# A change to a kernel

A Trainium2 kernel in raw Bass. Each change is traced through the code before it is run; then its result is given, and at the end why.

## The inputs

From the reference program:

~~~python
kernel_name = 'mk_cond_resid_d4_seqx_r2_3679d4'
~~~

The reference program's inputs, by name, type and shape:

~~~text
x: float32 [2, 2048, 512]
condB_zX: float32 [2]
condB_zY: float32 [2]
condB_zR: float32 [2]
itok_B_0_3: int32 [2]
itok_B_0_30: int32 [2]
itok_B_0_2: int32 [2]
L1_cond_lora_A: float32 [4, 16, 512]
L1_cond_lora_B: float32 [4, 512, 16]
L1_cond_lang_embed: float32 [4, 512]
L2_cond_W: float32 [32, 512, 512]
L2_cond_b: float32 [32, 512]
L3_cond_W1: float32 [512, 128]
L3_cond_b1: float32 [128]
L3_cond_v: float32 [128]
~~~

## The kernel

This version passes the check below. Parts that the changes do not touch are left out, as marked.

~~~python
from contextlib import ExitStack
import numpy as np
import concourse.bass as bass
from concourse import mybir
F32 = mybir.dt.float32
F32R = mybir.dt.float32r
I32 = mybir.dt.int32
ALU = mybir.AluOpType
ACT = mybir.ActivationFunctionType
AX_X = mybir.AxisListType.X
P = 128
NEG = -1.0e30
def fused_layers(nc, x, z_x, z_y, z_r, lang_ids, cat_ids, prompt_ids, lora_a, lora_b, lang_embed,
                 cat_w, cat_b, w1, b1, v, out):
    BATCH, S, D = x.shape
    RANK = lora_a.shape[1]
    ATT = w1.shape[1]
    KC = D // P
    T = 4
    ROWS = P * T
    GROUPS = S // ROWS
    NG = BATCH * GROUPS
    NBLK = S // P
    NHALF = T // 2
    assert (KC, NBLK, RANK, ATT) == (4, 16, 16, P) and T == KC
    with ExitStack() as ctx:
        def sb(name, shape, dt=F32):
            return ctx.enter_context(nc.sbuf_tensor(name, shape, dt))
        def sem(name):
# ... lines 30 to 36 stand in the diff
        row_no = sb("row_no", [P, NBLK], I32)
        row_nof = sb("row_nof", [P, NBLK])
        zs = sb("zs", [P, 3, BATCH])
        coef = sb("coef", [P, 2, BATCH])
        pid_i = sb("pid_i", [P, BATCH], I32)
# ... lines 42 to 46 left out
        count = sb("count", [P, BATCH, NBLK])
# ... lines 48 to 53 left out
        diagb = sb("diagb", [NBLK, NBLK])
# ... lines 55 to 61 stand in the diff
        e_lo = sb("e_lo", [P, NBLK], F32R)
        bmb = sb("bmb", [P, NBLK])
        zc = sb("zc", [P, NBLK])
        rz = sb("rz", [P, BATCH, NBLK])
# ... lines 66 to 68 left out
        at = [(nc.sbuf_base + 63) // 64 * 64]
# ... lines 70 to 74 left out
        def over(name, shape, dt, where, end):
            assert where + int(np.prod(shape[1:])) * 4 <= end
            return nc.alloc_sbuf_tensor_at(name, shape, dt, offset=where)
        (y0, y_at), (y1, _) = [sb_at(f"y{i}", [P, T + 2, D + 2]) for i in range(2)]
        y = [y0, y1]
        quad = [sb_at(f"quad{i}", [P, NHALF, D])[0] for i in range(2)]
        lap, _ = sb_at("lap", [P, NHALF, D])
        (x1a, x1_at), (x1b, _) = [sb_at(f"x1_{i}", [P, NHALF, D]) for i in range(2)]
        x1 = [x1a, x1b]
        (xh0, xt0_at), (xl0, _) = sb_at("xt_hi0", [P, KC, ROWS], F32R), sb_at("xt_lo0", [P, KC, ROWS], F32R)
        (xh1, xt1_at), (xl1, _) = sb_at("xt_hi1", [P, KC, ROWS], F32R), sb_at("xt_lo1", [P, KC, ROWS], F32R)
        xt_hi, xt_lo = [xh0, xh1], [xl0, xl1]
        xt_end = at[0]
        g_hi, g_lo, gw_hi, gw_lo, g_at = [], [], [], [], []
# ... lines 89 to 94 left out
        a_st, _ = sb_at("a_st", [P, D], F32R)
        b_st, _ = sb_at("b_st", [P, D], F32R)
        g_end = at[0]
        w1_sb, _ = sb_at("w1_sb", [P, KC, ATT])
        c_st = [sb_at(f"c_st{b}", [64, D], F32R)[0] for b in range(BATCH)]
# ... lines 100 to 106 stand in the diff
        a_raw = [x3[:, 20 + b, :] for b in range(BATCH)]
# ... lines 108 to 110 left out
        vec_rows = x3[0:BATCH * KC + 2, 17, 128:256]
        pool_tmp = x3[:, 17, 256:384]
        below, above = x3[:, 16, 0:P], x3[:, 16, P:2 * P]
        sel_f = x3[:, 16, 2 * P:4 * P].rearrange("p (i m) -> p i m", i=2)
        cbias = [x3[:, 14 + b, :] for b in range(BATCH)]
# ... lines 116 to 123 left out
        ot = [ot_all[:, i, :] for i in range(4)]
# ... lines 125 to 134 stand in the diff
        ph1 = over("ph1", [P, NBLK, P], F32R, g_at[1], g_end)
        pl1 = over("pl1", [P, NBLK, P], F32R, g_at[1] + 4 * row, g_end)
        us1 = over("us1", [P, NBLK, P], F32R, g_at[1] + 8 * row, g_end)
        ph, pl, us = [ph0, ph1], [pl0, pl1], [us0, us1]
        banks = [ctx.enter_context(nc.psum_tensor(f"bank{i}", [P, 512], F32)) for i in range(8)]
        main_ps, pre_ps, tr_ps, sc_ps, misc = banks[0:3], banks[3], banks[4:6], banks[6], banks[7]
        nm_ps = [misc, tr_ps[1]]
        z_ps = tr_ps[0]
        sum_ps = pre_ps
# ... lines 144 to 151 stand in the diff
        out_stored = [sem(f"out_stored{i}") for i in range(4)]
        pool_step = sem("pool_step")
        zeroed = sem("zeroed")
        consts_made = sem("consts_made")
        masks_made = sem("masks_made")
        pads_made = sem("pads_made")
        dve_step = sem("dve_step")
# ... lines 159 to 175 left out
        piece_hi = sem("piece_hi")
        piece_dve = sem("piece_dve")
        piece_act = sem("piece_act")
        g_split = sem("g_split")
        soft_pe = sem("soft_pe")
        soft_dve = sem("soft_dve")
        e_made = sem("e_made")
        e_split = sem("e_split")
        ew_made = sem("ew_made")
# ... lines 185 to 192 stand in the diff
        xl_dve = sem("xl_dve")
        xl_pool = sem("xl_pool")
        sums_made = sem("sums_made")
        cs_hi = sem("cs_hi")
        cs_made = sem("cs_made")
# ... lines 198 to 204 stand in the diff
        def count_of(mine, upto):
            return sum(1 for m in range(upto + 1) if mine(m))
# ... lines 207 to 215 left out
        def low_by_pool(blk):
            return blk in POOL_LOWS
        def wait_low(eng, blk):
            if low_by_pool(blk):
# ... lines 220 to 232 stand in the diff
        def y_count(n):
            return 16 * sum(y_loads(m) for m in range(n % 2, n + 1, 2))
        def wait_low_buffer(eng, blk):
# ... lines 236 to 242 left out
            else:
                eng.wait_ge(main_made, T * NG)
        def low_part(eng, blk):
            q = blk % NBLK
# ... lines 247 to 252 stand in the diff
            def load_group(n):
# ... lines 254 to 284 left out
            def load_weights(b):
                cat = sp.value_load(idx[0:1, b:b + 1], min_val=0, max_val=cat_w.shape[0] - 1)
                lang = sp.value_load(idx[0:1, BATCH + b:BATCH + b + 1], min_val=0, max_val=lora_a.shape[0] - 1)
                if b:
                    wait_piece_read(sp, PIECES * (b - 1) + 9)
                    sp.wait_ge(g_split, (KC + 1) * b)
                sp.dma_start(wg, cat_w[bass.ds(cat, 1)].rearrange("a (c p) o -> p (a c) o", p=P)
                             ).then_inc(w_loaded[b], 16)
                sp.dma_start(b_raw[b], lora_b[bass.ds(lang, 1)].rearrange("a (c p) r -> p (a c) r", p=P)
                             ).then_inc(w_loaded[b], 16)
                if b == 0:
                    sp.wait_ge(zeroed, 1)
                for i in range(4):
                    sp.dma_start(a_raw[b][32 * i:32 * i + RANK, :],
                                 lora_a[bass.ds(lang, 1)].rearrange("a r d -> (a r) d")
                                 ).then_inc(w_loaded[b], 16)
                sp.dma_start(b_bc[b], cat_b[bass.ds(cat, 1)].to_broadcast([P, D])).then_inc(w_loaded[b], 16)
            def load_embed(b):
# ... lines 303 to 316 stand in the diff
            for n in range(4, NG):
                load_group(n)
        @block.gpsimd
        def _(pool):
            steps = [0]
            def step(ins):
                steps[0] += 1
                ins.then_inc(pool_step, 1)
            def link(ins):
                step(ins)
                pool.wait_ge(pool_step, steps[0])
# ... lines 328 to 335 left out
                                    base=0, pattern=[[-1, P]], channel_multiplier=1))
# ... lines 337 to 343 stand in the diff
                                 y[n % 2][:, 1:T + 1, 2:D:D - 3]).then_inc(pads_made, 1)
            pads(0)
            step(pool.memset(below, 0.0))
# ... lines 347 to 352 stand in the diff
            step(pool.affine_select(out=above, in_=above, compare_op=ALU.is_ge, fill=1.0,
                                    base=0, pattern=[[1, P]], channel_multiplier=-1))
            pads(1)
            step(pool.affine_select(out=rep[:].rearrange("q (a m) -> q a m", m=NBLK),
                                    in_=rep[:].rearrange("q (a m) -> q a m", m=NBLK),
                                    compare_op=ALU.not_equal, fill=1.0,
# ... lines 359 to 365 stand in the diff
            link(pool.tensor_tensor(kind[:, 2, :], kind[:, 0, :], kind[:, 1, :], ALU.add))
# ... lines 367 to 375 left out
            for b in range(BATCH):
                link(pool.tensor_scalar(count[:, b, :], row_nof[:], count_ab[:, 0, b:b + 1], count_ab[:, 1, b:b + 1],
                                        ALU.mult, ALU.add))
                for m, parts, w in ((mask[:, b, :], ((below, 0), (ident, 1), (above, 2)), P),
                                    (bm[:, b, :], ((below, 0), (ident, NEG), (above, 2)), n),
                                    (bmt[:, b, :], ((below, 2), (ident, NEG), (above, 0)), n)):
                    for i, (c, by) in enumerate(parts):
# ... lines 383 to 385 left out
                        if i:
# ... lines 387 to 416 stand in the diff
                    act.wait_ge(coef_made, 1)
                act.wait_ge(pads_made, n + 1)
                if n:
                    act.wait_ge(l0_step, 10 * (n - 1) + 5 * (h + 1))
                act.activation(quad[h][:], y[n % 2][:, 1 + NHALF * h:1 + NHALF * (h + 1), 1:D + 1],
                               ACT.Identity, bias=coef[:, 1, b:b + 1], scale=coef[:, 0, b:b + 1]
                               ).then_inc(quad_made, 1)
            def split_hi(n, c):
                act.wait_ge(transposed, KC * n + c + 1)
                if n >= 2:
                    act.wait_ge(main_made, T * (n - 1))
                act.activation(xt_hi[n % 2][:, c, :], tr_ps[c % 2][:], ACT.Copy).then_inc(hi_made, 1)
# ... lines 429 to 485 left out
            def high_part(blk):
# ... lines 487 to 489 left out
                if blk >= NBLK:
                    act.wait_ge(pooled, blk - NBLK + 1)
                wait_x3(act, blk)
                act.activation(xh[:, q, :], x3[:, blk, :], ACT.Copy).then_inc(xh_made, 1)
# ... lines 494 to 511 stand in the diff
                if b:
# ... lines 513 to 522 stand in the diff
                               ).then_inc(out_act, 1)
# ... lines 524 to 553 stand in the diff
                        for q in range(4 * k, 4 * k + 4):
# ... lines 555 to 578 stand in the diff
                end_block(q)
        @block.tensor
        def _(pe):
            def piece(b, i):
# ... lines 583 to 620 left out
            def turn_chunk(n, c):
                if c == 0:
                    pe.wait_ge(l0_step, 10 * (n + 1))
                k = KC * n + c
                if k >= 2:
                    pe.wait_ge(lo_made, k - 1)
                rows = tr_ps[c % 2][:].rearrange("d (p t) -> d t p", t=T)
                for t in range(T):
                    m = pe.transpose(rows[:, t, :], x1[t // NHALF][:, t % NHALF, c * P:(c + 1) * P], ident[:])
                m.then_inc(transposed, 1)
# ... lines 631 to 646 left out
            def main_block(n, k):
                b, i, blk = n // GROUPS, n % 2, T * n + k
# ... lines 649 to 660 stand in the diff
            def score_group(n):
                pe.wait_ge(tanh_made, n + 1)
                if n == GROUPS:
                    pe.wait_ge(soft_dve, 1)
# ... lines 665 to 668 left out
            def soft_turn(b):
# ... lines 670 to 672 left out
                pe.transpose(misc[0:NBLK, 0:P], sc[:, b, :], ident[:]).then_inc(soft_pe, 1)
            def soft_spread(b):
                pe.wait_ge(soft_dve, 3 * b + 2)
# ... lines 676 to 707 stand in the diff
                    pe.wait_ge(ew_made, 8 * (b + 1))
                    if b == 0:
                        pe.wait_ge(tanh_made, NG)
# ... lines 711 to 715 left out
# ... lines 716 to 738 stand in the diff
            piece(0, 0)
            for c in range(KC):
# ... lines 741 to 758 stand in the diff
# ... lines 759 to 761 left out
                    if n == NG - 2:
# ... lines 763 to 766 left out
                        elif k == 3:
# ... lines 768 to 796 stand in the diff
            def link(ins):
                chain[0] += 1
                ins.then_inc(dve_step, 1)
                dve.wait_ge(dve_step, chain[0])
# ... lines 801 to 809 left out
            def piece(b, i):
# ... lines 811 to 824 left out
                elif i == 11:
                    dve.wait_ge(piece_hi, 7 * b + 7)
# ... lines 827 to 839 stand in the diff
# ... lines 840 to 860 left out
            def split_lo(n, c):
                dve.wait_ge(hi_made, KC * n + c + 1)
                if n >= 2:
                    dve.wait_ge(main_made, T * (n - 1))
                dve.tensor_tensor(xt_lo[n % 2][:, c, :], tr_ps[c % 2][:], xt_hi[n % 2][:, c, :].bitcast(F32),
                                  ALU.subtract).then_inc(lo_made, 1)
            def soft_take(b):
                dve.wait_ge(score_made, GROUPS * (b + 1))
                dve.tensor_copy(sc[:, b, :], sc_ps[:, b * NBLK:(b + 1) * NBLK]).then_inc(soft_dve, 1)
            def soft_scan(b):
                dve.wait_ge(soft_pe, 3 * b + 1)
                if b == 0:
# ... lines 873 to 878 stand in the diff
                chain[0] += 1
                link(dve.tensor_tensor_scan(pmx[:, 1:P + 1], s16[:], s16[:], NEG, ALU.max, ALU.max))
                dve.tensor_scalar(diagb[:], ident[0:NBLK, 0:NBLK], pmx[:, P:P + 1], None, ALU.mult
                                  ).then_inc(dve_step, 1)
# ... lines 883 to 885 left out
            def soft_max(b):
# ... lines 887 to 892 left out
                link(dve.scalar_tensor_tensor(mrow[:], sfx[:, 1:P + 1], pen[0:NBLK, 2, b:b + 1], mrow[:],
                                              ALU.add, ALU.max))
# ... lines 895 to 910 stand in the diff
                if k >= 2:
                    dve.wait_ge(wt_lo, 2 * (k - 1))
                p = pu[:, j % 2, 0, :, :]
                for i in range(4):
                    dve.scalar_tensor_tensor(p[:, i, :], nm_ps[j % 2][:, i * P:(i + 1) * P],
                                             sc[:, b, 4 * j + i:4 * j + i + 1], mask[:, b, :], ALU.add, ALU.add)
# ... lines 917 to 933 stand in the diff
                dve.tensor_tensor(us[b][64:P, c, :], pu[64:P, j % 2, 1, :, :], us[b][64:P, c, :].bitcast(F32),
                                  ALU.subtract).then_inc(wt_lo, 1)
                dve.tensor_tensor(pl[b][:, c, :], pu[:, j % 2, 0, :, :], ph[b][:, c, :].bitcast(F32), ALU.subtract
                                  ).then_inc(wt_lo, 1)
            def sums_lo(b):
                dve.wait_ge(cs_hi, b + 1)
                for s in (32, 96):
                    m = dve.tensor_tensor(cs[s:s + 32, :], sum_ps[s:s + 32, :], cs[s:s + 32, :].bitcast(F32),
# ... lines 942 to 1001 stand in the diff
                        if k == 0:
                            soft_scan(0)
                        elif k == 1:
# ... lines 1005 to 1042 stand in the diff
                end_block(q)
        @block.sync
        def _(sp):
            for blk in range(BATCH * NBLK):
                b, q = divmod(blk, NBLK)
                wait_out(sp, blk)
                sp.dma_start(out[b, q * P:(q + 1) * P, :], ot[blk % 4]).then_inc(out_stored[blk % 4], 16)
# ... lines 1050 to 1055 stand in the diff
        "L1_cond_lora_B", "L1_cond_lang_embed", "L2_cond_W", "L2_cond_b", "L3_cond_W1", "L3_cond_b1", "L3_cond_v"]
def kernel(**inputs):
# ... lines 1058 to 1061 left out
    for name in _INS:
        a = np.ascontiguousarray(inputs[name])
        arrays[f"in_{name}"] = a
        args.append(nc.dram_tensor(f"in_{name}", a.shape, mybir.dt.from_np(a.dtype), kind="ExternalInput").ap())
    shape = tuple(inputs["x"].shape)
    args.append(nc.dram_tensor("out", shape, F32, kind="ExternalOutput").ap())
# ... lines 1068 to 1070 left out
~~~

## The check

Each version is built for the chip and then run in the instruction-level simulator with its race detector on. The run must end, and the outputs must be finite and agree with the reference within bounds. A version can fail by a data race, a semaphore race, a deadlock, NaN or inf, wrong values, a read of memory that it has not written, or a refusal by the build. The simulator fills memory that was never written with NaN and refuses most reads of bytes that still belong to an earlier tile.

## Change 1, to the kernel above

~~~diff
--- before.py
+++ after.py
@@ -30,7 +30,7 @@
             return ctx.enter_context(nc.semaphore(name))
         x3 = sb("x3", [P, BATCH * NBLK, D])
         ident = sb("ident", [P, P])
-        ident_r = sb("ident_r", [NBLK, NBLK], F32R)
+        pick = sb("pick", [32 + NBLK, NBLK], F32R)
         ones = sb("ones", [P, P])
         rep = sb("rep", [NBLK, P])
         sel = sb("sel", [P, 2, P], F32R)
@@ -55,7 +55,9 @@
         xb16 = sb("xb16", [NBLK, NBLK])
         tmp16 = sb("tmp16", [NBLK, NBLK])
         be = sb("be", [NBLK, 1])
-        zb = sb("zb", [NBLK, 1])
+        e_quad = sb("e_quad", [P, P])
+        zb = sb("zb", [P, BATCH, 2], F32R)
+        ones_r = sb("ones_r", [P, 2], F32R)
         esub = sb("esub", [P, NBLK])
         e_f = sb("e_f", [P, NBLK])
         e_hi = sb("e_hi", [P, NBLK], F32R)
@@ -100,7 +102,7 @@
         ct, _ = sb_at("ct", [P, KC])
         pbias, _ = sb_at("pbias", [P, BATCH])
         h_t, _ = sb_at("h_t", [P, ROWS])
-        assert at[0] <= nc.sbuf_usable_end, at[0]
+        assert at[0] <= nc.sbuf_usable_end, at[0] - nc.sbuf_usable_end
         wg = x3[:, 24:24 + KC, :]
         gt = x3[:, 28:28 + KC, :]
         l1w = [x3[:, 22 + b, :].rearrange("p (c m) -> p c m", c=KC) for b in range(BATCH)]
@@ -125,10 +127,10 @@
         spare = y_at + NBLK * row
         small = []
         for name, w, dt in (("s16", P, F32), ("pmx", P + 1, F32), ("sfx", P + 1, F32), ("mrow", P, F32),
-                            ("nmh", P, F32R), ("nml", P, F32R)):
-            small.append(over(name, [NBLK, w], dt, spare, x1_at))
+                            ("nm_st", P, F32R)):
+            small.append(over(name, [32 + NBLK if name == "nm_st" else NBLK, w], dt, spare, x1_at))
             spare += (w * 4 + 31) // 32 * 32
-        s16, pmx, sfx, mrow, nmh, nml = small
+        s16, pmx, sfx, mrow, nm_st = small
         cs = over("cs", [P, D], F32R, g_at[0] + 8 * row, g_at[1])
         us0 = over("us0", [P, NBLK, P], F32R, g_at[0], g_at[1])
         pu = over("pu", [P, 2, 2, 4, P], F32, g_at[0] + 4 * row, g_at[0] + 8 * row)
@@ -144,8 +146,10 @@
         def piece_bank(b, i):
             if b:
                 return misc
-            return [misc, main_ps[0], main_ps[1], main_ps[2]][i % 4] if i < 6 else [misc, sc_ps][i % 2]
+            return [misc, main_ps[1], main_ps[2], sc_ps][i % 4] if i < 6 else [misc, sc_ps][i % 2]
         idx_loaded = sem("idx_loaded")
+        zs_loaded = sem("zs_loaded")
+        vec_loaded = sem("vec_loaded")
         small_loaded = sem("small_loaded")
         w_loaded = [sem(f"w_loaded{b}") for b in range(BATCH)]
         y_loaded = [sem(f"y_loaded{i}") for i in range(2)]
@@ -185,8 +189,11 @@
         nm_made = sem("nm_made")
         arg_made = sem("arg_made")
         exp_made = sem("exp_made")
+        e_spread = sem("e_spread")
+        zb_hi = sem("zb_hi")
+        zb_made = sem("zb_made")
         z_made = sem("z_made")
-        diag_made = sem("diag_made")
+        rz_made = sem("rz_made")
         wt_hi = sem("wt_hi")
         wt_lo = sem("wt_lo")
         xh_made = sem("xh_made")
@@ -198,7 +205,8 @@
         pooled = sem("pooled")
         out_act = sem("out_act")
         out_dve = sem("out_dve")
-        N_SMALL = 7 + BATCH
+        out_pool = sem("out_pool")
+        N_VEC = BATCH + 2
         N_WLOAD = 7
         PIECES = 13
         BY_ACT = (6, 7, 8, 9, 10, 12)
@@ -220,13 +228,18 @@
                 eng.wait_ge(xl_pool, count_of(low_by_pool, blk))
             else:
                 eng.wait_ge(xl_dve, count_of(lambda m: not low_by_pool(m), blk))
-        def ends_on_dve(blk):
-            return blk % 2 == 1
+        def shared_end(blk):
+            return blk in SHARED_ENDS
+        def wait_bank_taken(eng, blk):
+            if shared_end(blk):
+                eng.wait_ge(out_act, count_of(shared_end, blk))
+            else:
+                eng.wait_ge(out_dve, count_of(lambda m: not shared_end(m), blk))
         def wait_out(eng, blk):
-            if ends_on_dve(blk):
-                eng.wait_ge(out_dve, count_of(ends_on_dve, blk))
+            if shared_end(blk):
+                eng.wait_ge(out_pool, count_of(shared_end, blk))
             else:
-                eng.wait_ge(out_act, count_of(lambda m: not ends_on_dve(m), blk))
+                eng.wait_ge(out_dve, count_of(lambda m: not shared_end(m), blk))
         def y_loads(n):
             g = n % GROUPS
             return (3 if g == 0 else 1) + (3 if g == GROUPS - 1 else 1) + 1
@@ -247,6 +260,8 @@
             wait_low_buffer(eng, blk)
             eng.wait_ge(xh_made, blk + 1)
             return eng.tensor_tensor(xl[q], x3[:, blk, :], xh[:, q, :].bitcast(F32), ALU.subtract)
+        def turn_at(n):
+            return {2: (0, 1), 3: (2, 3)} if n == 0 else {0: (0, 1), 1: (2, 3)}
         block = ctx.enter_context(nc.Block())
         @block.sync
         def _(sp):
@@ -303,14 +318,17 @@
                 lang = sp.value_load(idx[0:1, BATCH + b:BATCH + b + 1], min_val=0, max_val=lora_a.shape[0] - 1)
                 sp.dma_start(vec_rows[b * KC:(b + 1) * KC, :],
                              lang_embed[bass.ds(lang, 1)].rearrange("a (c p) -> (a c) p", p=P)
-                             ).then_inc(small_loaded, 16)
+                             ).then_inc(vec_loaded, 16)
             sp.dma_start(idx[0:1, 0:BATCH], cat_ids.rearrange("(a n) -> a n", a=1)).then_inc(idx_loaded, 16)
             sp.dma_start(idx[0:1, BATCH:2 * BATCH], lang_ids.rearrange("(a n) -> a n", a=1)).then_inc(idx_loaded, 16)
             load_group(0)
             sp.wait_ge(idx_loaded, 32)
-            load_weights(0)
             for b in range(BATCH):
                 load_embed(b)
+            load_weights(0)
+            sp.dma_start(pid_i[:], prompt_ids.rearrange("(a n) -> a n", a=1).to_broadcast([P, BATCH])
+                         ).then_inc(small_loaded, 16)
+            sp.dma_start(w1_sb[:], w1.rearrange("(c p) a -> p c a", p=P)).then_inc(small_loaded, 16)
             for n in range(1, 4):
                 load_group(n)
             load_weights(1)
@@ -337,7 +355,9 @@
             for i, at_row in ((0, RANK), (0, 32 + RANK), (1, 0), (1, 32)):
                 link(pool.affine_select(out=sel_f[:, i, :], in_=sel_f[:, i, :], compare_op=ALU.not_equal, fill=1.0,
                                         base=-at_row, pattern=[[0, P]], channel_multiplier=1))
-            pool.memset(ones[:], 1.0).then_inc(consts_made, 1)
+            step(pool.memset(ones_r[:].bitcast(F32), 1.0))
+            link(pool.memset(ones[:], 1.0))
+            pool.engine_nop().then_inc(consts_made, 1)
             def pads(n):
                 pool.wait_ge(y_loaded[n % 2], y_count(n))
                 pool.tensor_copy(y[n % 2][:, 1:T + 1, 0:D + 2:D + 1],
@@ -347,6 +367,7 @@
             step(pool.memset(above, 0.0))
             step(pool.memset(rep[:], 0.0))
             step(pool.memset(ew[:].bitcast(F32), 0.0))
+            step(pool.memset(e_quad[:], 0.0))
             pool.wait_ge(pool_step, steps[0])
             step(pool.affine_select(out=below, in_=below, compare_op=ALU.is_ge, fill=1.0,
                                     base=0, pattern=[[-1, P]], channel_multiplier=1))
@@ -359,7 +380,7 @@
                                     base=0, pattern=[[0, P // NBLK], [-1, NBLK]], channel_multiplier=1))
             link(pool.iota(row_no[:], [[P, NBLK]], base=1, channel_multiplier=1))
             link(pool.tensor_copy(row_nof[:], row_no[:]))
-            pool.wait_ge(small_loaded, 16 * N_SMALL)
+            pool.wait_ge(small_loaded, 32)
             link(pool.tensor_copy(pidf[:], pid_i[:]))
             link(pool.tensor_scalar(kind[:, 0, :], pidf[:], 0.0, None, ALU.is_equal))
             link(pool.tensor_scalar(kind[:, 1, :], pidf[:], 1.0, None, ALU.is_equal))
@@ -387,30 +408,51 @@
                             link(pool.tensor_tensor(m, m, d, ALU.add))
                 pads(2 + b)
             pool.engine_nop().then_inc(masks_made, 1)
-            for n in range(2 + BATCH, NG):
+            def piece_low(b, i):
+                pool.wait_ge(piece_hi, 7 * b + i + 1)
+                if i == 1:
+                    pool.tensor_tensor(c_st[b][32:64, :], cbias[b][32:64, :], c_st[b][32:64, :].bitcast(F32),
+                                       ALU.subtract).then_inc(g_split, 1)
+                    pool.wait_ge(g_split, (KC + 1) * b + 1)
+                else:
+                    pool.tensor_tensor(g_lo[b][:, i - 2, :], wg[:, i - 2, :], g_hi[b][:, i - 2, :].bitcast(F32),
+                                       ALU.subtract).then_inc(g_split, 1)
+            for i in range(1, 6):
+                piece_low(1, i)
+                if i == 3:
+                    pads(2 + BATCH)
+            for n in range(3 + BATCH, NG):
                 pads(n)
             def weights_of_sums(b):
-                pool.wait_ge(e_split, 2 * (b + 1))
+                pool.wait_ge(e_split, b + 1)
                 if b:
                     pool.wait_ge(sums_made, b)
                 for i in range(4):
                     pool.tensor_copy(ew[:, 32 * i::P + 1], e_hi[:].bitcast(F32)).then_inc(ew_made, 1)
                     pool.tensor_copy(ew[:, 32 * i + NBLK::P + 1], e_lo[:].bitcast(F32)).then_inc(ew_made, 1)
-            for b in range(BATCH):
-                weights_of_sums(b)
-                for q in range(NBLK):
-                    if low_by_pool(b * NBLK + q):
-                        low_part(pool, b * NBLK + q).then_inc(xl_pool, 1)
+            def end_block(blk):
+                if shared_end(blk):
+                    pool.wait_ge(out_act, count_of(shared_end, blk))
+                    pool.tensor_tensor(ot[blk % 4], ot[blk % 4], x3[:, blk, :], ALU.add).then_inc(out_pool, 1)
+            weights_of_sums(0)
+            for q in range(NBLK):
+                end_block(q)
+                if q and low_by_pool(NBLK + q - 1):
+                    low_part(pool, NBLK + q - 1).then_inc(xl_pool, 1)
+                if q == 8:
+                    weights_of_sums(1)
+            if low_by_pool(2 * NBLK - 1):
+                low_part(pool, 2 * NBLK - 1).then_inc(xl_pool, 1)
+            for q in range(NBLK, 2 * NBLK):
+                end_block(q)
         @block.scalar
         def _(act):
-            for dst, src in ((zs[:, 0, :], z_x.rearrange("(a n) -> a n", a=1).to_broadcast([P, BATCH])),
-                             (zs[:, 1, :], z_y.rearrange("(a n) -> a n", a=1).to_broadcast([P, BATCH])),
-                             (zs[:, 2, :], z_r.rearrange("(a n) -> a n", a=1).to_broadcast([P, BATCH])),
-                             (vec_rows[BATCH * KC:BATCH * KC + 1, :], b1.rearrange("(a n) -> a n", a=1)),
-                             (vec_rows[BATCH * KC + 1:BATCH * KC + 2, :], v.rearrange("(a n) -> a n", a=1)),
-                             (pid_i[:], prompt_ids.rearrange("(a n) -> a n", a=1).to_broadcast([P, BATCH])),
-                             (w1_sb[:], w1.rearrange("(c p) a -> p c a", p=P))):
-                act.dma_start(dst, src).then_inc(small_loaded, 16)
+            for i, src in enumerate((z_x, z_y, z_r)):
+                act.dma_start(zs[:, i, :], src.rearrange("(a n) -> a n", a=1).to_broadcast([P, BATCH])
+                              ).then_inc(zs_loaded, 16)
+            for i, src in enumerate((b1, v)):
+                act.dma_start(vec_rows[BATCH * KC + i:BATCH * KC + i + 1, :], src.rearrange("(a n) -> a n", a=1)
+                              ).then_inc(vec_loaded, 16)
             def make_quad(n, h):
                 b = n // GROUPS
                 if n == 0 and h == 0:
@@ -494,18 +536,20 @@
             def soft_exp(b):
                 act.wait_ge(soft_dve, 3 * b + 3)
                 act.activation(e_f[:], esub[:], ACT.Exp).then_inc(e_made, 1)
+            def zb_parts(b):
+                act.wait_ge(soft_pe, 3 * b + 3)
+                act.activation(zb[:, b, :], misc[:, 0:2], ACT.Copy).then_inc(zb_hi, 1)
             def chunk_exp(b, j):
                 act.wait_ge(arg_made, 4 * b + j + 1)
-                for i in range(2):
+                for i in (1, 0):
                     t = pu[:, j % 2, i, :, :]
                     act.activation(t, t, ACT.Exp).then_inc(exp_made, 1)
-            def chunk_hi(b, j):
                 if b and j == 0:
                     act.wait_ge(main_made, T * NG)
                 c = slice(4 * j, 4 * j + 4)
+                act.wait_ge(exp_made, 8 * b + 2 * j + 1)
+                act.activation(us[b][:, c, :], pu[:, j % 2, 1, :, :], ACT.Copy).then_inc(wt_hi, 1)
                 act.wait_ge(exp_made, 8 * b + 2 * j + 2)
-                act.activation(us[b][:, c, :], pu[:, j % 2, 1, :, :], ACT.Copy).then_inc(wt_hi, 1)
-                act.wait_ge(diag_made, 4 * b + j + 1)
                 act.activation(ph[b][:, c, :], pu[:, j % 2, 0, :, :], ACT.Copy).then_inc(wt_hi, 1)
             def sums_hi(b):
                 act.wait_ge(sums_made, b + 1)
@@ -513,10 +557,11 @@
                     act.wait_ge(pooled, NBLK * b)
                 act.activation(cs[:], sum_ps[:], ACT.Copy).then_inc(cs_hi, 1)
             def end_block(blk):
-                if ends_on_dve(blk):
+                if not shared_end(blk):
                     return
                 b, q = divmod(blk, NBLK)
                 act.wait_ge(pooled, blk + 1)
+                act.wait_ge(rz_made, blk // 4 + 1)
                 if blk >= 4:
                     act.wait_ge(out_stored[blk % 4], 16 * (blk // 4))
                 act.activation(ot[blk % 4], main_ps[blk % 3][:], ACT.Copy, scale=rz[:, b, q:q + 1]
@@ -524,30 +569,31 @@
             make_quad(0, 0)
             make_quad(0, 1)
             build_cols(0)
+            make_quad(1, 0)
             piece(0, 0)
             for c in range(KC):
                 split_hi(0, c)
+            make_quad(1, 1)
             for i in range(1, 6):
                 piece(0, i)
-            make_quad(1, 0)
-            make_quad(1, 1)
-            make_quad(2, 0)
             for n in range(NG):
                 for k in range(T):
-                    if k < 2 and n + 1 < NG:
-                        split_hi(n + 1, 2 * k)
-                        split_hi(n + 1, 2 * k + 1)
                     if n == 0:
                         for i in LEAD_PIECES[k]:
                             piece(0, i)
-                    if k == 0 and n + 2 < NG:
+                    if n + 1 < NG and k in turn_at(n):
+                        for c in turn_at(n)[k]:
+                            split_hi(n + 1, c)
+                    if k == 0 and 1 <= n < NG - 2:
                         make_quad(n + 2, 1)
                     if k == 0 and n:
                         tanh(n)
-                    if 1 <= n < 4 and k < len(NEXT_PIECES[n - 1]):
+                    if 1 <= n < 4:
                         for i in NEXT_PIECES[n - 1][k]:
                             piece(1, i)
                     take_block(T * n + k)
+                    if n == 0 and k in (2, 3):
+                        make_quad(2, k - 2)
                     if k == T - 1 and n + 3 < NG:
                         make_quad(n + 3, 0)
                     if n == NG - 2:
@@ -555,24 +601,23 @@
                             high_part(q)
                         if k == 2:
                             soft_exp(0)
+                        if k == 3:
+                            zb_parts(0)
                     if n == NG - 1:
                         chunk_exp(0, k)
-                        if k:
-                            chunk_hi(0, k - 1)
                 if n == 0:
                     tanh(0)
                     build_cols(1)
-            chunk_hi(0, 3)
             sums_hi(0)
             soft_exp(1)
             for q in range(NBLK):
                 end_block(q)
+                if q == 2:
+                    zb_parts(1)
                 if q >= 1:
                     high_part(NBLK + q - 1)
-                if q % 3 == 1 and q // 3 < 4:
-                    chunk_exp(1, q // 3)
-                if q % 3 == 0 and 1 <= q // 3 <= 4:
-                    chunk_hi(1, q // 3 - 1)
+                if q % 3 == 2 and q >= 5:
+                    chunk_exp(1, q // 3 - 1)
             high_part(2 * NBLK - 1)
             sums_hi(1)
             for q in range(NBLK, 2 * NBLK):
@@ -649,12 +694,14 @@
                 if k == 0:
                     pe.wait_ge(lo_made, KC * (n + 1))
                     if n % GROUPS == 0:
-                        pe.wait_ge(g_split, (KC + 1) * (b + 1))
+                        pe.wait_ge(g_split, (KC + 1) * (b + 1) if n else 1)
                 if blk >= 3:
                     wait_x3(pe, blk - 3)
                 rows = slice(k * P, (k + 1) * P)
                 pe.matmul(main_ps[blk % 3][:], sel[0:64, 1, :], c_st[b][:], start=True, stop=False)
                 for c in range(KC):
+                    if blk == 0:
+                        pe.wait_ge(g_split, 2 + c)
                     m = three(main_ps[blk % 3][:], xt_hi[i][:, c, rows], xt_lo[i][:, c, rows],
                               g_hi[b][:, c, :], g_lo[b][:, c, :], False, c == KC - 1)
                 m.then_inc(main_made, 1)
@@ -676,32 +723,32 @@
                 pe.matmul(misc[:, 0:NBLK], ones[0:NBLK, :], diagb[:], start=True, stop=True)
                 pe.matmul(misc[:, NBLK:2 * NBLK], rep[:], xb16[:], start=True, stop=True).then_inc(soft_pe, 1)
             def soft_zb(b):
-                pe.wait_ge(e_made, b + 1)
+                pe.wait_ge(e_spread, b + 1)
                 pe.wait_ge(soft_dve, 3 * b + 3)
-                pe.matmul(misc[0:NBLK, 0:1], e_f[:], ones[:, 0:1], start=True, stop=True).then_inc(soft_pe, 1)
+                pe.matmul(misc[:, 0:2], e_quad[:], ones[:, 0:2], start=True, stop=True).then_inc(soft_pe, 1)
             def chunk_max(b, j):
                 if j == 0:
                     pe.wait_ge(soft_dve, 3 * b + 3)
-                if j < 2:
-                    pe.wait_ge(e_split, 2 * b + 1)
-                else:
+                    pe.wait_ge(zb_made, b + 1)
+                if 4 * b + j >= 2:
                     pe.wait_ge(arg_made, 4 * b + j - 1)
                 for k in range(4):
                     q = 4 * j + k
-                    o = nm_ps[j % 2][:, k * P:(k + 1) * P]
-                    one = ident_r[:, q:q + 1].to_broadcast([NBLK, P])
-                    pe.matmul(o, one, nmh[:], start=True, stop=False)
-                    m = pe.matmul(o, one, nml[:], start=False, stop=True)
+                    m = pe.matmul(nm_ps[j % 2][:, k * P:(k + 1) * P],
+                                  pick[:, q:q + 1].to_broadcast([32 + NBLK, P]), nm_st[:], start=True, stop=True)
                 m.then_inc(nm_made, 1)
             def chunk_sum(b, j):
-                pe.wait_ge(exp_made, 8 * b + 2 * j + 2)
-                if 4 * b + j:
-                    pe.wait_ge(diag_made, 4 * b + j)
-                for k in range(4):
-                    q = 4 * j + k
-                    o = z_ps[:, q:q + 1]
-                    pe.matmul(o, pu[:, j % 2, 0, k, :], ones[:, 0:1], start=True, stop=False)
-                    m = pe.matmul(o, pu[0:NBLK, j % 2, 1, k, :], zb[:], start=False, stop=True)
+                k = 4 * b + j
+                pe.wait_ge(wt_lo, 2 * (k + 1))
+                if j == 0:
+                    pe.wait_ge(zb_made, b + 1)
+                if k:
+                    pe.wait_ge(rz_made, k)
+                for q in range(4 * j, 4 * j + 4):
+                    o = z_ps[:, 2 * q:2 * q + 2]
+                    pe.matmul(o, ph[b][:, q, :], ones_r[:], start=True, stop=False)
+                    pe.matmul(o, pl[b][:, q, :], ones_r[:], start=False, stop=False)
+                    m = pe.matmul(o, us[b][:, q, :], zb[:, b, :], start=False, stop=True)
                 m.then_inc(z_made, 1)
             def sums(b, q):
                 if q == 0:
@@ -716,23 +763,36 @@
                 m = pe.matmul(sum_ps[:], lhs, xl[q], start=False, stop=(q == NBLK - 1))
                 if q == NBLK - 1:
                     m.then_inc(sums_made, 1)
-            def pool_block(b, q):
+            def pool_own(b, q):
                 blk = NBLK * b + q
-                if q % 4 == 0:
-                    pe.wait_ge(wt_lo, 2 * (4 * b + q // 4 + 1))
                 if blk < 3:
                     wait_x3(pe, BATCH * NBLK - 3 + (blk + 1) % 3)
                 else:
-                    wait_out(pe, blk - 3)
+                    wait_bank_taken(pe, blk - 3)
                 o = main_ps[blk % 3][:]
                 pe.matmul(o, ph[b][:, q, :], xh[:, q, :], start=True, stop=False)
                 pe.matmul(o, ph[b][:, q, :], xl[q], start=False, stop=False)
                 pe.matmul(o, pl[b][:, q, :], xh[:, q, :], start=False, stop=False)
+            def pool_others(b, q):
                 if q == 0:
                     pe.wait_ge(cs_made, b + 1)
-                pe.matmul(o, us[b][:, q, :], cs[:], start=False, stop=True).then_inc(pooled, 1)
+                pe.matmul(main_ps[(NBLK * b + q) % 3][:], us[b][:, q, :], cs[:], start=False, stop=True
+                          ).then_inc(pooled, 1)
+            def pool_blocks(b, between):
+                chunk_sum(b, 0)
+                for q in range(3):
+                    pool_own(b, q)
+                for q in range(3):
+                    pool_others(b, q)
+                between(2)
+                for q in range(3, NBLK):
+                    if q % 4 == 0:
+                        chunk_sum(b, q // 4)
+                    pool_own(b, q)
+                    pool_others(b, q)
+                    between(q)
             pe.wait_ge(consts_made, 1)
-            pe.wait_ge(small_loaded, 16 * N_SMALL)
+            pe.wait_ge(vec_loaded, 16 * N_VEC)
             pe.transpose(tr_ps[0][:, 0:BATCH * KC + 2], vec_rows, ident[0:BATCH * KC + 2, 0:BATCH * KC + 2]
                          ).then_inc(vec_rows_turned, 1)
             pe.wait_ge(vec_made, 1)
@@ -741,18 +801,19 @@
                 turn_chunk(0, c)
             for i in range(1, 6):
                 piece(0, i)
+            pe.wait_ge(small_loaded, 32)
             for n in range(NG):
                 if n:
                     pre_group(n)
                 for k in range(T):
                     main_block(n, k)
-                    if k < 2 and n + 1 < NG:
-                        turn_chunk(n + 1, 2 * k)
-                        turn_chunk(n + 1, 2 * k + 1)
                     if n == 0:
                         for i in LEAD_PIECES[k]:
                             piece(0, i)
-                    if 1 <= n < 4 and k < len(NEXT_PIECES[n - 1]):
+                    if n + 1 < NG and k in turn_at(n):
+                        for c in turn_at(n)[k]:
+                            turn_chunk(n + 1, c)
+                    if 1 <= n < 4:
                         for i in NEXT_PIECES[n - 1][k]:
                             piece(1, i)
                     if n == 1 and k == 0:
@@ -768,29 +829,23 @@
                             soft_zb(0)
                     if n == NG - 1:
                         chunk_max(0, k)
-                        if k:
-                            chunk_sum(0, k - 1)
                 if n == 0:
                     pre_group(0)
-            chunk_sum(0, 3)
             for q in range(NBLK):
                 sums(0, q)
                 if q == 4:
                     soft_turn(1)
                 if q == 10:
                     soft_spread(1)
-            for q in range(NBLK):
-                pool_block(0, q)
-                if q == 0:
+            def between(q):
+                if q == 2:
                     soft_zb(1)
-                if q % 3 == 1 and q // 3 < 4:
-                    chunk_max(1, q // 3)
-                if q % 3 == 0 and 1 <= q // 3 <= 4:
-                    chunk_sum(1, q // 3 - 1)
+                if q % 3 == 1 and q // 3 - 1 < 4:
+                    chunk_max(1, q // 3 - 1)
+            pool_blocks(0, between)
             for q in range(NBLK):
                 sums(1, q)
-            for q in range(NBLK):
-                pool_block(1, q)
+            pool_blocks(1, lambda q: None)
         @block.vector
         def _(dve):
             chain = [0]
@@ -827,13 +882,13 @@
                     m = dve.tensor_tensor(gw_lo[b][:].rearrange("p c a -> p (c a)"), src[:],
                                           gw_hi[b][:].rearrange("p c a -> p (c a)").bitcast(F32), ALU.subtract)
                 m.then_inc(piece_dve, 1)
-            def piece_low(b, i):
-                dve.wait_ge(piece_hi, 7 * b + i + 1)
+            def piece_low(i):
+                dve.wait_ge(piece_hi, i + 1)
                 if i == 1:
-                    dve.tensor_tensor(c_st[b][32:64, :], cbias[b][32:64, :], c_st[b][32:64, :].bitcast(F32),
+                    dve.tensor_tensor(c_st[0][32:64, :], cbias[0][32:64, :], c_st[0][32:64, :].bitcast(F32),
                                       ALU.subtract).then_inc(g_split, 1)
                 else:
-                    dve.tensor_tensor(g_lo[b][:, i - 2, :], wg[:, i - 2, :], g_hi[b][:, i - 2, :].bitcast(F32),
+                    dve.tensor_tensor(g_lo[0][:, i - 2, :], wg[:, i - 2, :], g_hi[0][:, i - 2, :].bitcast(F32),
                                       ALU.subtract).then_inc(g_split, 1)
             def stencil(n, h, o):
                 b = n // GROUPS
@@ -873,6 +928,7 @@
                     dve.wait_ge(masks_made, 1)
                     link(dve.memset(pmx[:, 0:1], NEG))
                     link(dve.memset(sfx[:, P:P + 1], NEG))
+                    link(dve.memset(nm_st[:].bitcast(F32), 0.0))
                 link(dve.tensor_copy(s16[:], misc[0:NBLK, 0:P]))
                 dve.tensor_tensor_scan(sfx[:, P - 1::-1], s16[:, P - 1::-1], s16[:, P - 1::-1], NEG,
                                        ALU.max, ALU.max).then_inc(dve_step, 1)
@@ -895,16 +951,26 @@
                 link(dve.scalar_tensor_tensor(mrow[:], s16[:], pen[0:NBLK, 1, b:b + 1], mrow[:], ALU.add, ALU.max))
                 if b:
                     dve.wait_ge(nm_made, 4 * b)
-                link(dve.tensor_scalar(nmh[:], mrow[:], -1.0, None, ALU.mult))
-                dve.scalar_tensor_tensor(nml[:], mrow[:], -1.0, nmh[:].bitcast(F32), ALU.mult, ALU.subtract
-                                         ).then_inc(soft_dve, 1)
+                link(dve.tensor_scalar(nm_st[0:NBLK, :], mrow[:], -1.0, None, ALU.mult))
+                dve.scalar_tensor_tensor(nm_st[32:32 + NBLK, :], mrow[:], -1.0, nm_st[0:NBLK, :].bitcast(F32),
+                                         ALU.mult, ALU.subtract).then_inc(soft_dve, 1)
             def soft_split(b):
-                dve.wait_ge(soft_pe, 3 * b + 3)
-                dve.tensor_copy(zb[:], misc[0:NBLK, 0:1]).then_inc(e_split, 1)
+                dve.wait_ge(e_made, b + 1)
+                if b:
+                    dve.wait_ge(soft_pe, 3 * b)
+                dve.tensor_copy(e_quad[:].rearrange("p (g m) -> p g m", g=4)[:, :, 0:NBLK],
+                                e_f[:].rearrange("p (o m) -> p o m", o=1).to_broadcast([P, 4, NBLK])
+                                ).then_inc(e_spread, 1)
                 if b:
                     dve.wait_ge(ew_made, 8 * b)
                 link(dve.tensor_copy(e_hi[:], e_f[:]))
                 dve.tensor_tensor(e_lo[:], e_f[:], e_hi[:].bitcast(F32), ALU.subtract).then_inc(e_split, 1)
+            def zb_lows(b):
+                dve.wait_ge(zb_hi, b + 1)
+                for i in (32, 96):
+                    m = dve.tensor_tensor(zb[i:i + 32, b, :], misc[i:i + 32, 0:2], zb[i:i + 32, b, :].bitcast(F32),
+                                          ALU.subtract)
+                m.then_inc(zb_made, 1)
             def chunk_args(b, j):
                 dve.wait_ge(nm_made, 4 * b + j + 1)
                 k = 4 * b + j
@@ -917,17 +983,11 @@
                 dve.tensor_tensor(pu[:, j % 2, 1, :, :], nm_ps[j % 2][:].rearrange("p (q i) -> p q i", q=4),
                                   bmb[:, 4 * j:4 * j + 4].rearrange("p (q o) -> p q o", o=1).to_broadcast([P, 4, P]),
                                   ALU.add).then_inc(arg_made, 1)
-            def chunk_diag(b, j):
+            def chunk_rz(b, j):
                 dve.wait_ge(z_made, 4 * b + j + 1)
                 c = slice(4 * j, 4 * j + 4)
-                link(dve.tensor_tensor(zc[:, c], z_ps[:, c], count[:, b, c], ALU.mult))
-                dve.reciprocal(rz[:, b, c], zc[:, c]).then_inc(dve_step, 1)
-                chain[0] += 1
-                p = pu[:, j % 2, 0, :, :]
-                for i in range(4):
-                    m = dve.scalar_tensor_tensor(p[:, i, :], ident[:], zc[:, 4 * j + i:4 * j + i + 1], p[:, i, :],
-                                                 ALU.mult, ALU.add)
-                m.then_inc(diag_made, 1)
+                link(dve.tensor_tensor(zc[:, c], z_ps[:, 8 * j:8 * j + 8:2], count[:, b, c], ALU.mult))
+                dve.reciprocal(rz[:, b, c], zc[:, c]).then_inc(rz_made, 1)
             def chunk_lo(b, j):
                 c = slice(4 * j, 4 * j + 4)
                 dve.wait_ge(wt_hi, 2 * (4 * b + j) + 2)
@@ -942,60 +1002,71 @@
                                           ALU.subtract)
                 m.then_inc(cs_made, 1)
             def end_block(blk):
-                if not ends_on_dve(blk):
+                b, q = divmod(blk, NBLK)
+                if q % 4 == 0:
+                    chunk_rz(b, q // 4)
+                if shared_end(blk):
                     return
-                b, q = divmod(blk, NBLK)
                 dve.wait_ge(pooled, blk + 1)
+                dve.wait_ge(rz_made, blk // 4 + 1)
                 if blk >= 4:
                     dve.wait_ge(out_stored[blk % 4], 16 * (blk // 4))
-                dve.tensor_scalar(ot[blk % 4], main_ps[blk % 3][:], rz[:, b, q:q + 1], None, ALU.mult
-                                  ).then_inc(out_dve, 1)
+                dve.scalar_tensor_tensor(ot[blk % 4], main_ps[blk % 3][:], rz[:, b, q:q + 1], x3[:, blk, :],
+                                         ALU.mult, ALU.add).then_inc(out_dve, 1)
             def low(blk):
                 if not low_by_pool(blk):
                     low_part(dve, blk).then_inc(xl_dve, 1)
-            dve.wait_ge(small_loaded, 16 * N_SMALL)
+            dve.wait_ge(zs_loaded, 48)
             link(dve.tensor_scalar(coef[:, 0, :], zs[:, 2, :], -1.0, None, ALU.mult))
             link(dve.tensor_tensor(z_sum[:], zs[:, 0, :], zs[:, 1, :], ALU.add))
             link(dve.tensor_scalar(z_sum[:], z_sum[:], -2.0, 1.0, ALU.mult, ALU.add))
             dve.tensor_tensor(coef[:, 1, :], z_sum[:], zs[:, 2, :], ALU.add).then_inc(coef_made, 1)
+            dve.wait_ge(consts_made, 1)
+            link(dve.tensor_copy(sel[:], sel_f))
+            link(dve.memset(pick[:].bitcast(F32), 0.0))
+            link(dve.tensor_copy(pick[0:NBLK, :], ident[0:NBLK, 0:NBLK]))
+            link(dve.tensor_copy(pick[32:32 + NBLK, :], ident[32:32 + NBLK, 32:32 + NBLK]))
+            for o in range(4):
+                stencil(0, 0, o)
             dve.wait_ge(vec_rows_turned, 1)
             dve.tensor_copy(vec[:], tr_ps[0][:, 0:BATCH * KC + 2]).then_inc(vec_made, 1)
-            dve.wait_ge(consts_made, 1)
-            link(dve.tensor_copy(sel[:], sel_f))
-            link(dve.tensor_copy(ident_r[:], ident[0:NBLK, 0:NBLK]))
-            for o in range(5):
-                stencil(0, 0, o)
+            stencil(0, 0, 4)
+            for o in range(3):
+                stencil(0, 1, o)
             build_lhs(0)
-            for o in range(5):
+            for o in range(3, 5):
                 stencil(0, 1, o)
             piece(0, 0)
-            for c in range(2):
+            for c in range(KC):
                 split_lo(0, c)
-            for i in range(1, 6):
+            piece(0, 1)
+            for i in range(2, 6):
                 piece(0, i)
-                piece_low(0, i)
-                if i in (2, 3):
-                    split_lo(0, i)
+                piece_low(i - 1)
+            piece_low(5)
             for h in range(2):
                 for o in range(5):
                     stencil(1, h, o)
             for n in range(NG):
                 ops = [(h, o) for h in range(2) for o in range(5)] if n + 2 < NG else []
                 for k in range(T):
-                    for _ in range((3, 1, 3, 3)[k]):
-                        if ops:
-                            stencil(n + 2, *ops.pop(0))
-                    if k < 2 and n + 1 < NG:
-                        split_lo(n + 1, 2 * k)
-                        split_lo(n + 1, 2 * k + 1)
                     if n == 0:
                         for i in LEAD_PIECES[k]:
                             piece(0, i)
-                    if 1 <= n < 4 and k < len(NEXT_PIECES[n - 1]):
+                    if 1 <= n < 4:
                         for i in NEXT_PIECES[n - 1][k]:
-                            piece(1, i)
-                            if 1 <= i < 6:
-                                piece_low(1, i)
+                            if i == 0:
+                                piece(1, i)
+                    for _ in range((0, 0, 0, 2)[k] if n == 0 else (3, 1, 3, 3)[k]):
+                        if ops:
+                            stencil(n + 2, *ops.pop(0))
+                    if n + 1 < NG and k in turn_at(n):
+                        for c in turn_at(n)[k]:
+                            split_lo(n + 1, c)
+                    if 1 <= n < 4:
+                        for i in NEXT_PIECES[n - 1][k]:
+                            if i:
+                                piece(1, i)
                     if n == GROUPS and k == 0:
                         soft_take(0)
                     if n == NG - 2:
@@ -1005,38 +1076,36 @@
                             soft_max(0)
                         elif k == 3:
                             soft_split(0)
-                        if k == 3:
                             for q in range(4):
                                 low(q)
+                            zb_lows(0)
                     if n == NG - 1:
-                        if k == 0:
-                            for q in range(4, 12):
-                                low(q)
+                        if k:
+                            chunk_lo(0, k - 1)
                         chunk_args(0, k)
-                        if k:
-                            chunk_diag(0, k - 1)
-                            chunk_lo(0, k - 1)
+                        for q in range(4 + 3 * k, 7 + 3 * k):
+                            low(q)
                         if k == 2:
                             soft_take(1)
                 if n == 0:
+                    while ops:
+                        stencil(2, *ops.pop(0))
                     build_lhs(1)
-            chunk_diag(0, 3)
             chunk_lo(0, 3)
-            for q in range(12, NBLK):
-                low(q)
             soft_scan(1)
             soft_max(1)
             sums_lo(0)
             soft_split(1)
             for q in range(NBLK):
                 end_block(q)
+                if q == 2:
+                    zb_lows(1)
                 if q:
                     low(NBLK + q - 1)
-                if q % 3 == 1 and q // 3 < 4:
-                    chunk_args(1, q // 3)
-                if q % 3 == 0 and 1 <= q // 3 <= 4:
-                    chunk_diag(1, q // 3 - 1)
-                    chunk_lo(1, q // 3 - 1)
+                if q % 3 == 1 and 1 <= q // 3 <= 4:
+                    chunk_args(1, q // 3 - 1)
+                if q % 3 == 0 and 2 <= q // 3 <= 5:
+                    chunk_lo(1, q // 3 - 2)
             low(2 * NBLK - 1)
             sums_lo(1)
             for q in range(NBLK, 2 * NBLK):
@@ -1050,6 +1119,7 @@
             for i in range(4):
                 sp.wait_ge(out_stored[i], 16 * (BATCH * NBLK // 4))
 POOL_LOWS = tuple(range(17, 32, 2))
+SHARED_ENDS = (2, 6, 10, 14)
 LEAD_PIECES = [(6, 7), (8, 9), (10, 11), (12,)]
 NEXT_PIECES = [[(0,), (1,), (2,), (3,)], [(4,), (5,), (6,), (7,)], [(8,), (9,), (10, 11), (12,)]]
 _INS = ["x", "condB_zX", "condB_zY", "condB_zR", "itok_B_0_3", "itok_B_0_30", "itok_B_0_2", "L1_cond_lora_A",
~~~

### Trace

1. The hunks in order.
- `ident_r` becomes `pick` [48,16] F32R. New SBUF tensors: `e_quad` [P,P], `zb` [P,2,2] F32R, `ones_r` [P,2] F32R.
- `nmh`, `nml` become one `nm_st` of 48 partitions in the spare area.
- `piece_bank` for i<6 drops main_ps[0] and takes sc_ps.
- Semaphores: `zs_loaded`, `vec_loaded`, `e_spread`, `zb_hi`, `zb_made`, `rz_made`, `out_pool` are new; `diag_made` goes.
- Block ends: ACT scales into `ot` and Pool adds x3 for 2, 6, 10, 14; DVE does both for the rest.
- Small loads are split over three semaphores. `piece_low` of b=1 and g_split 6..10 move to Pool.
- ACT: `chunk_hi` is folded into `chunk_exp`, `zb_parts` is added, and quads and splits move.
- PE: `chunk_max` is one matmul, and `chunk_sum` reads ph, pl, us and writes z_ps in pairs of columns. `pool_blocks` is new, and block 0 waits g_split per chunk.
- DVE: `zb_lows` and `chunk_rz` are added, `chunk_diag` goes, and the lows and stencils are reordered.

2. Loads. ACT gives zs_loaded 3·16=48, and DVE waits 48. vec_loaded gets two embeds plus b1 and v, 4·16=64=16·N_VEC. small_loaded gets pid_i and w1_sb, 32; Pool waits 32, and PE waits 32 before the n loop, ahead of pieces 6 and up. Whether an omitted body reads w1_sb earlier is not printed.

3. Is piece_bank safe? Pieces 0..5 go to misc, main1, main2, sc, misc, main1. Block 0 goes to main_ps[0], which no piece uses. Piece 7 reuses sc after piece 3: PE issues it after `main_block(0,0)`, which waited `g_split, 2 + c` up to 5, after DVE's piece_low(5). Block 1 into main1 follows the same wait. The first matmul reads c_st[0] behind g_split 1. Closed.

4. g_split now has two incrementing engines. Could Pool's increments meet a wait for 1..5? Pool first waits piece_hi 9, made by ACT's piece(1,1) from w_loaded[1] data; load_weights(1) waits g_split 5. Pool's first increment is therefore the sixth. `main_block(4,0)` waits 10.

5. Does Pool stall? It runs piece_low 1, 2, 3 (piece_hi 9, 10, 11), pads(4), then 4, 5 (12, 13), pads(5). ACT in n=1 does pieces 0..3 by k=3 and only then `make_quad(4,0)`, waiting pads_made 5. In n=2 pieces 4 and 5 come at k=0 and 1, and make_quad(5,0) at k=3. No cycle. cbias[1] is x3 block 15, overwritten by take_block(15) in n=3; ACT has passed pads_made 5 by then, behind Pool's explicit wait on g_split 6. Blocks 24..27 are behind g_split 10.

6. Lead order. ACT quads go (0,0),(0,1),(1,0),(1,1),(2,0),(2,1),(3,0). make_quad(3,0) at n=0, k=3 waits l0_step 25. DVE needs quads (2,0) and (2,1), issued before it, and split_hi(1,2..3), also before it. DVE's leftover stencils then raise l0_step past 25. At n=1, k=0 DVE waits piece(1,0) before split_lo(2,·): PE turn_chunk(2,1) waits lo_made 8, already reached with group 1, so PE gets to piece(1,0). If DVE stencils wait for transposed 8, turn_chunk(1,3) needs lo_made 6 only. No cycle shows.

7. nm_st. The memset to zero is linked, the hi part goes to rows 0..15 and the lo part to 32..47. `pick` holds the identity in rows 0..15 and 32..47 and zero in 16..31, so one K=48 matmul gives hi+lo. The STT's inputs both start in partition 0, its output at 32. The overwrite for b=1 waits nm_made 4. The area shrinks by one 512-byte tile.

8. Z. e_quad is zeroed by Pool (DVE waits masks_made in soft_scan(0)), and columns 32g+m get e_f. misc rows 16..31 of each quadrant come out 0. zb has hi in quadrants 0 and 2, lo in 1 and 3. us has hi in rows 0..63 and the residue in 64..127, so the four quadrants give (us_hi+us_lo)(zb_hi+zb_lo), once each. The own part is ph·1+pl·1. The e_quad rewrite waits soft_pe 3, after soft_zb(0). `ones_r` is linked before consts_made.

9. misc order. soft_zb writes, `zb_parts` waits soft_pe 3b+3, `zb_lows` waits zb_hi, chunk_max(b,0) waits zb_made. ACT and DVE never meet there. With chunk_sum(0,3) gone before sums, could soft_turn(1) overwrite misc before chunk_args(0,2) reads it? Its waits are omitted, but it transposes sc[:,1], made by soft_take(1), which DVE runs after chunk_args(0,2) and whose increment follows it on the FIFO engine.

10. z_ps pairs: columns 2q, 2q+1 up to 31. Each group closes before the next start. chunk_sum k waits rz_made k; chunk_rz increments after the linked read of `8*j:8*j+8:2`, four columns. chunk_sum(1,0) waits rz_made 4, made at DVE end_block(12).

11. NG-1=7. chunk_args(0,0) → chunk_exp(0,0) → chunk_lo(0,0) at k=1. DVE low(12) at k=2 may wait main_made 32: main_block(7,3) needs only block 28 taken, and chunk_max(0,2) before it needs arg_made 1. chunk_max(0,3) needs arg_made 2, already done. Thus DVE is freed. ph0 is written one k earlier, still after take_block(28). Its exact placement is omitted.

12. Batch 0 pooling. between(4), (7), (10), (13) issue chunk_max(1,0..3); DVE args follow at 4, 7, 10, 13, ACT exps at 5, 8, 11, 14, DVE lows at 6, 9, 12, 15. chunk_args(1,2) waits wt_lo 10, from chunk_lo(1,0) at q=6; chunk_args(1,3) waits 12, from q=9. PE own(5) waits out_act 1 for block 2, and ACT end_block(2) needs pooled 3 and rz_made 1. PE does others(2) before own(3), and DVE ran chunk_rz(0,0) at q=0. zb_lows(1) at q=2 waits on ACT q=2 and on between(2). No cycle.

13. Ends. Block 6: ACT waits out_stored[2] 16, which follows Pool's out_pool 1. Pool's add waits out_act. Pool low(17) at q=2 waits xh_made 18 from ACT q=2. Pool's weights_of_sums(1) at q=8 waits e_split 2, now one increment per batch, and sums_made 1. Result (Σ)·rz + x3 replaces the old diagonal term zc·x.

14. Space: growth is about 550 bytes in the base. The total cannot be formed from the printed lines.

15. No fault was found. The riskiest access is Pool's late read of x3 block 15 and wg for batch 1, closed by pads_made 5 and `g_split` 10. What remains is risk in omitted bodies (w1_sb readers, ph0's place) and in SBUF space. The forecast is a pass.

Verdict before the run: it passes the check (chance of passing: 77 in 100).

### Result

The version passed the check.

## Why change 1 passed

A near version deadlocked:

~~~text
DeadlockException: Deadlock detected!
simulate(): machine quiescent with 28 timeline(s) still parked — deadlock:
  core 0 I-2020: parked on SemWait { wait: SyncWait { sync_type: semaphore, id: 162, ant_name: Some("out_dve"), wait_mode: sem_ge_imm, wait_value: Some(4), wait_reg: None }, receive_overhead_ns: 29 }
  core 0 I-2858: parked on SemWait { wait: SyncWait { sync_type: semaphore, id: 154, ant_name: Some("xh_made"), wait_mode: sem_ge_imm, wait_value: Some(19), wait_reg: None }, receive_overhead_ns: 7 }
[cut]
~~~

From that version to this one:

~~~diff
--- before.py
+++ after.py
@@ -617,6 +617,6 @@
                 if q >= 1:
                     high_part(NBLK + q - 1)
-                if q % 3 == 2 and q // 3 < 4:
-                    chunk_exp(1, q // 3)
+                if q % 3 == 2 and q >= 5:
+                    chunk_exp(1, q // 3 - 1)
             high_part(2 * NBLK - 1)
             sums_hi(1)
~~~

In batch 0's pooling loop ACT must supply x-high parts before it blocks on `arg_made`. The line that keeps this is `if q % 3 == 2 and q >= 5:` with `chunk_exp(1, q // 3 - 1)`, so the exponentials run at q = 5, 8, 11, 14. DVE produces their arguments at q = 4, 7, 10, 13.

In the near version `chunk_exp(1, 0)` ran at q = 2 and waited for `arg_made` 5. DVE makes that only in `chunk_args(1, 0)` at q = 4. At q = 3 DVE first runs `low(NBLK + q - 1)`, that is `low(18)`, which is not in `POOL_LOWS` and waits `xh_made` 19. ACT's `high_part(18)` sits at q = 3, behind the parked exponential, so the two wait for each other.

The message shows the `xh_made` 19 wait, likely this one. The `out_dve` 4 wait follows: counts 1 to 4 are blocks 0, 1, 3, 4, and block 4 ends after `low(18)`. It is likely PE's `pool_own` of block 7 or the store of block 4. The ACT wait is not in the printed part.

Now at q = 5 ACT has issued high parts 16 to 20, and DVE's q = 4 needs nothing beyond them. The rule comes from the code's in-order streams and its waits.

The trace in hindsight. The forecast was right. Step 12 decided it: args at 4, 7, 10, 13, exps at 5, 8, 11, 14 and lows at 6, 9, 12, 15 all recount. It closed "No cycle" without setting DVE's `low(18)` and its `xh_made` 19 against ACT's `high_part(18)`, the link that broke the near version, and step 15 named another access as riskiest.

Step 1 is false in one entry: "New SBUF tensors" includes `zb`, which existed as `[NBLK, 1]` and is enlarged.

Steps 2, 6, 9 and 11 rested partly on left-out bodies: readers of `w1_sb`, stencil waits, `soft_turn`'s waits, the low-buffer wait and where `ph0` lies. Step 14 had no space total. The pass settles these for build and simulator only; on a chip they are not run.

To carry over. When a software-pipelined loop's calls are shifted on one engine, compare the iteration of each blocking wait with the iteration of its producer on the other engine. Include what that producer's engine must first receive from the waiting engine.
